# Quantise phase with a bf16 exponent source and a reordered Vector-engine tail; weight rounding split across two engines; job-mask set-up moved into the first job

A Trainium2 kernel in raw Bass, reviewed for correctness before it was run.

## The reference

~~~python
import numpy as np
import jax
import jax.numpy as jnp
def _softmax(x, axis=-1):
    return jax.nn.softmax(x, axis=axis)
def _gelu(x):
    return jax.nn.gelu(x, approximate=True)
def _silu(x):
    return jax.nn.silu(x)
def _sigmoid(x):
    return jax.nn.sigmoid(x)
def _layernorm(x, axis=-1, eps=1e-05):
    m = jnp.mean(x, axis=axis, keepdims=True)
    v = jnp.var(x, axis=axis, keepdims=True)
    return (x - m) / jnp.sqrt(v + eps)
def _scatter_add(tgt, idx, src, axis=0):
    return tgt.at[idx].add(src)
def _segment_sum(src, seg, n):
    return jax.ops.segment_sum(src, seg, n)
kernel_name = 'mk_flamingo_gated_d1_seqx_r4_8c2ff1'
def setup_inputs(seed: int=0):
    np.random.seed(seed)
    _w = jnp.asarray
    def _rec_inputs():
        import jax
        import jax.numpy as jnp
        _rk = jax.random.key(seed)
        x = -0.000125 + 0.9999 * jax.random.normal(jax.random.fold_in(_rk, 1), (4, 512, 512), jnp.float32)
        _lenS = 512 - jax.random.randint(jax.random.fold_in(_rk, 7), (4,), 0, max(1, 512 // 4) + 1, jnp.int32)
        _lenS2 = 512 - jax.random.randint(jax.random.fold_in(_rk, 8), (4,), 0, max(1, 512 // 4) + 1, jnp.int32)
        itok_BxS_13_99985 = jax.random.randint(jax.random.fold_in(_rk, 11), (4, 512), 13, 99986, jnp.int32)
        _ctx_2048P = jax.random.normal(jax.random.fold_in(_rk, 12), (4, 16, 512), jnp.float32)
        _ctx_2048c = jax.random.dirichlet(jax.random.fold_in(_rk, 512), 0.3 * jnp.ones((16,), jnp.float32), (4, 512))
        _ctx_2048t = jnp.einsum('bsk,bkd->bsd', _ctx_2048c, _ctx_2048P)
        _ctx_2048t = _ctx_2048t * jax.lax.rsqrt(jnp.mean(jnp.square(_ctx_2048t)) + 1e-12) * 0.953939
        ctx_2048 = 6.82029e-06 + 0.0200006 * (_ctx_2048t + 0.3 * jax.random.normal(jax.random.fold_in(_rk, 612), (4, 512, 512), jnp.float32))
        _g = jax.random.normal(jax.random.fold_in(_rk, 9001), (2, 1), jnp.float32)
        _g = jnp.sign(_g) * jnp.maximum(jnp.abs(_g), 1.0) + (_g == 0) * 1.0
        g_xattn = _g[0]
        g_ffn = _g[1]
        return (x, itok_BxS_13_99985, ctx_2048, g_xattn, g_ffn)
    x, itok_BxS_13_99985, ctx_2048, g_xattn, g_ffn = _rec_inputs()
    def _L0_xattn_setup():
        import jax, jax.numpy as jnp
        import numpy as np
        B, S, D = (4, 1024, 512)
        E = 4
        F = 2048 // E
        VOCAB = 25000
        key = jax.random.key(seed)
        k1, k2, k3, k4, k5 = jax.random.split(key, 5)
        hidden_states = jax.random.normal(k1, (B, S, D), dtype=jnp.float32)
        token_ids = jax.random.randint(k2, (B, S), 0, VOCAB, dtype=jnp.int64)
        Wg = jax.random.normal(k3, (E, F, D), dtype=jnp.float32) * 0.02
        Wu = jax.random.normal(k4, (E, F, D), dtype=jnp.float32) * 0.02
        Wd = jax.random.normal(k5, (E, D, F), dtype=jnp.float32) * 0.02
        return {'hidden_states': hidden_states, 'token_ids': token_ids, 'Wg': Wg, 'Wu': Wu, 'Wd': Wd}
    _L0_xattn_all = _L0_xattn_setup()
    _L0_xattn_in = {k: v for k, v in _L0_xattn_all.items() if k in ()}
    del _L0_xattn_all
    def _L0_ffn_setup():
        import jax, jax.numpy as jnp
        import numpy as np
        E4M3_MAX = 448.0
        def _quant_e4m3(t):
            amax = jnp.max(jnp.abs(t)).astype(jnp.float32)
            scale = jnp.maximum(amax / E4M3_MAX, 1e-12)
            fp8 = (t.astype(jnp.float32) / scale).astype(jnp.float8_e4m3fn)
            return (fp8, scale)
        def _scaled_mm(a_fp8, b_fp8, sa, sb):
            acc = jnp.matmul(a_fp8.astype(jnp.float32), b_fp8.astype(jnp.float32))
            return (acc * (sa * sb)).astype(jnp.bfloat16)
        key = jax.random.key(seed)
        k1, k2 = jax.random.split(key)
        x = jax.random.normal(k1, (4, 512, 512), dtype=jnp.bfloat16)
        weight = (jax.random.normal(k2, (512, 512), dtype=jnp.bfloat16) * 0.02).astype(jnp.bfloat16)
        return {'x': x, 'weight': weight}
    _L0_ffn_all = _L0_ffn_setup()
    _L0_ffn_in = {k: v for k, v in _L0_ffn_all.items() if k in ('weight',)}
    del _L0_ffn_all
    return {'x': x, 'itok_BxS_13_99985': itok_BxS_13_99985, 'ctx_2048': ctx_2048, 'g_xattn': g_xattn, 'g_ffn': g_ffn, 'L0_ffn_weight': _L0_ffn_in['weight']}
def reference(x, itok_BxS_13_99985, ctx_2048, g_xattn, g_ffn, L0_ffn_weight):
    import jax
    import jax.numpy as jnp
    def _L0_xattn_ref(hidden_states, token_ids, Wg, Wu, Wd):
        import jax, jax.numpy as jnp
        import numpy as np
        B, S, D = (4, 1024, 512)
        E = 4
        F = 2048 // E
        VOCAB = 25000
        tokens_per_expert = VOCAB // E
        tid = jnp.clip(token_ids, 0, VOCAB - 1)
        expert_ids = jnp.minimum(tid // tokens_per_expert, E - 1)
        out = jnp.zeros_like(hidden_states)
        for e in range(E):
            g = jax.nn.silu(jnp.einsum('bsd,fd->bsf', hidden_states, Wg[e]))
            u = jnp.einsum('bsd,fd->bsf', hidden_states, Wu[e])
            y = jnp.einsum('bsf,df->bsd', g * u, Wd[e])
            out = jnp.where((expert_ids == e)[..., None], y, out)
        return out
    def _L0_ffn_ref(x, weight):
        import jax, jax.numpy as jnp
        import numpy as np
        E4M3_MAX = 448.0
        def _quant_e4m3(t):
            amax = jnp.max(jnp.abs(t)).astype(jnp.float32)
            scale = jnp.maximum(amax / E4M3_MAX, 1e-12)
            fp8 = (t.astype(jnp.float32) / scale).astype(jnp.float8_e4m3fn)
            return (fp8, scale)
        def _scaled_mm(a_fp8, b_fp8, sa, sb):
            acc = jnp.matmul(a_fp8.astype(jnp.float32), b_fp8.astype(jnp.float32))
            return (acc * (sa * sb)).astype(jnp.bfloat16)
        w_fp8, w_scale = _quant_e4m3(weight)
        x2d = x.reshape(-1, x.shape[-1])
        x_fp8, x_scale = _quant_e4m3(x2d)
        out2d = _scaled_mm(x_fp8, w_fp8.T, x_scale, w_scale)
        return out2d.reshape(*x.shape[:-1], out2d.shape[-1])
    x = x + jnp.tanh(g_xattn[0]) * _L0_xattn_ref(_layernorm(x, axis=-1), itok_BxS_13_99985, ctx_2048, ctx_2048, ctx_2048)
    x = x + jnp.tanh(g_ffn[0]) * _L0_ffn_ref(_layernorm(x, axis=-1), L0_ffn_weight)
    return x
_drawn_inputs = setup_inputs
def setup_inputs(seed=0):
    import zlib
    import numpy as np
    out = dict(_drawn_inputs(seed))
    spreads = {}
    factors = {}
    for name, (base, spread) in spreads.items():
        noise = np.random.default_rng([zlib.crc32(name.encode()), seed]).standard_normal(out[name].shape)
        drawn = base * np.exp(spread * noise) if base else spread * noise
        out[name] = jnp.asarray(drawn.astype(out[name].dtype))
    for name, factor in factors.items():
        out[name] = (out[name] * factor).astype(out[name].dtype)
    return out
~~~

## The kernel before

This version passed the check below.

Parts that the change does not touch are left out, as marked.

~~~python
from contextlib import ExitStack
import concourse.bass as bass
from concourse import mybir
ALU = mybir.AluOpType
ACT = mybir.ActivationFunctionType
AX = mybir.AxisListType
F32 = mybir.dt.float32
F16 = mybir.dt.float16
BF16 = mybir.dt.bfloat16
I32 = mybir.dt.int32
I16 = mybir.dt.int16
P = 128
VOCAB = 25000
EPS = 1e-5
H_SHIFT = 10
EXP_MASK = 0x7F800000
ONE = 1 << 23
BIAS = 127
ROW_MIN, ROW_MAX = 34, 104
NB = 4
E4M3_MAX = 448.0
def gated_experts_kernel(nc, x, ids, ctx_t, g_x, g_f, wf_t, out):
    T, D = x.shape
    E = ctx_t.shape[0]
    K = D // P
    TILES = T // P
    JOBS = TILES + E - 1
    C = ids.shape[1]
    PER = VOCAB // E
    assert ids.shape == (P, C) and P * C == T and D * 4 == 2048
    with ExitStack() as stack:
        def sb(name, shape, dt):
            return stack.enter_context(nc.sbuf_tensor(name, shape, dt))
        def psum(name, shape, dt):
            return stack.enter_context(nc.psum_tensor(name, shape, dt))
        def sem(name):
            return stack.enter_context(nc.semaphore(name))
# ... lines 38 to 71 left out
        bound = sb("bound", [P, E], F32)
        job_e = sb("job_e", [P, JOBS], F32)
        job_slot = sb("job_slot", [P, JOBS], F32)
        slot_e = sb("slot_e", [P, JOBS], F32)
        mask = sb("mask", [P, JOBS], F32)
        job_expert_i = sb("job_expert_i", [1, JOBS], I32)
        job_tile_i = sb("job_tile_i", [1, JOBS], I32)
        g_s = sb("g_s", [P, 2], F32)
        tg = sb("tg", [P, 2], F32)
        row_sq = sb("row_sq", [P, E], F32)
        half_i = sb("half_i", [P, E], I32)
        half_f = sb("half_f", [P, E], F32)
        w_bits = sb("w_bits", [P, E, 4], I32)
        job_is = sb("job_is", [P, E, JOBS], F32)
        table_loaded = sb("table_loaded", [P, 1], F32)
        job_of = sb("job_of", [P, E, JOBS], F32)
        job_inv_a = sb("job_inv_a", [P, JOBS], F32)
        job_z_mul = sb("job_z_mul", [P, JOBS], F32)
        job_mul = sb("job_mul", [P, JOBS], F32)
        diag = sb("diag", [P, P], F32)
        wf_max = sb("wf_max", [P, 2], F32)
# ... lines 93 to 96 left out
        x_scale = sb("x_scale", [P, 1], F32)
        x_inv = sb("x_inv", [P, 1], F32)
        out_scale = sb("out_scale", [P, 1], F32)
        x1 = sb("x1", [P, TILES * D], F32)
        w32 = sb("w32", [P, E * K * D], F32)
        h2 = w32
        w_hi = sb("w_hi", [P, E * K * D], F16)
        w_lo = sb("w_lo", [P, E * K * D], F16)
        hT_hi = sb("hT_hi", [P, TILES * D], F16)
# ... lines 106 to 114 left out
        rstd1 = sb("rstd1", [P, 1], F32)
        nmr1 = sb("nmr1", [P, 1], F32)
        bn2 = sb("bn2", [P, 6], F32)
        mv2 = sb("mv2", [P, 2], F32)
        var2 = sb("var2", [P, 1], F32)
        rstd2 = sb("rstd2", [P, 1], F32)
        nmr2 = sb("nmr2", [P, 1], F32)
        wf = sb("wf", [P, K * D], BF16)
        wf_v = sb("wf_v", [P, K * D], F32)
        wf_e = sb("wf_e", [P, K * D], BF16)
        wf_m = sb("wf_m", [P, K * D], BF16)
        wf_q = sb("wf_q", [P, K * D], BF16)
        v_vt = w_hi[:, :].bitcast(F32)
        v = v_vt[:, 0:NB * D].rearrange("p (b d) -> p b d", b=NB)
        vt = v_vt[:, NB * D:2 * NB * D].rearrange("p (b d) -> p b d", b=NB)
        ve = sb("ve", [P, NB, D], BF16)
        vm = sb("vm", [P, NB, D], BF16)
        q8 = sb("q8", [P, NB, D], BF16)
        qT = sb("qT", [P, NB, D], BF16)
        y8 = sb("y8", [P, NB, D], BF16)
        a_ps = psum("a_ps", [P, D], F32)
        y_ps = psum("y_ps", [P, D], F32)
        hT_ps = psum("hT_ps", [P, D], F32)
        zT_ps = psum("zT_ps", [P, D], F32)
        r_ps = psum("r_ps", [P, 512], F32)
        c_ps = psum("c_ps", [P, 512], F32)
        n_ps = psum("n_ps", [P, 512], F32)
# ... lines 142 to 144 left out
        NQ = len(qT_ps)
        base_ps = r_ps[:, 0:E]
        start_ps = c_ps[:, 64:64 + E + 1]
        sort_ps = c_ps[:, 0:TILES]
        ids_loaded, g_loaded, wf_loaded = sem("ids_loaded"), sem("g_loaded"), sem("wf_loaded")
        w_loaded = [sem(f"w_loaded{e}") for e in range(E)]
        x_gathered = [sem(f"x_gathered{i}") for i in range(TILES)]
        stored = sem("stored")
        pool_const, pool_fill = sem("pool_const"), sem("pool_fill")
        route = sem("route")
        sums_done, sort_done = sem("sums_done"), sem("sort_done")
        onehot_done = sem("onehot_done")
        tokens_ready, jobs_ready = sem("tokens_ready"), sem("jobs_ready")
        tanh_done = sem("tanh_done")
        squares_done, norms_done, norms_read = sem("squares_done"), sem("norms_done"), sem("norms_read")
        w_scales, job_scales = sem("w_scales"), sem("job_scales")
        wf_step, wf_max_done, wf_scaled = sem("wf_step"), sem("wf_max_done"), sem("wf_scaled")
        nmr1_done, nmr2_done = sem("nmr1_done"), sem("nmr2_done")
        w_hi_done, w_lo_done = sem("w_hi_done"), sem("w_lo_done")
        bn1_done, mv1_done, var1_done, rstd1_done = sem("bn1_done"), sem("mv1_done"), sem("var1_done"), sem("rstd1_done")
        bn2_done, mv2_done, var2_done, rstd2_done = sem("bn2_done"), sem("mv2_done"), sem("var2_done"), sem("rstd2_done")
        h_done, hT_done = sem("h_done"), sem("hT_done")
        hT_hi_done, hT_lo_done = sem("hT_hi_done"), sem("hT_lo_done")
        a_done, silu_done, z_done, zT_done = sem("a_done"), sem("silu_done"), sem("z_done"), sem("zT_done")
        zT_hi_done, zT_lo_done, y_done, x1_done = sem("zT_hi_done"), sem("zT_lo_done"), sem("y_done"), sem("x1_done")
        h2_done, rmax_done = sem("h2_done"), sem("rmax_done")
        wfv_done, wfe_done, wfm_done, wft_done, wfq_done = (sem("wfv_done"), sem("wfe_done"), sem("wfm_done"),
                                                            sem("wft_done"), sem("wfq_done"))
        xm_step, xmax_done = sem("xm_step"), sem("xmax_done")
        v_done, ve_done, vm_done, vt_done = sem("v_done"), sem("ve_done"), sem("vm_done"), sem("vt_done")
        q8_done = [sem(f"q8_done{i}") for i in range(TILES)]
        qT_done, qT_copied, f_done, y8_done, out_done = (sem("qT_done"), sem("qT_copied"), sem("f_done"),
                                                         sem("y8_done"), sem("out_done"))
        M_OFF = 64 - BIAS
        SCALES = [(-1, BIAS + 15 - M_OFF),
# ... lines 180 to 182 left out
        S_W, INV_A, Z_MUL, INV_Y = range(4)
        def w_scale(e, n):
            return w_bits[:, e, n:n + 1].bitcast(F32)
        def chunk(t, i, k):
            return t[:, bass.ds(i * D + k * P, P)]
        def block_of(t, i):
            return t[:, bass.ds(i * D, D)]
        def w_block(t, e, k):
            return t[:, bass.ds(e * (K * D) + k * D, D)]
        STORE_LAG = 4
        def on_pool(i):
            return i % 4 != 3
        block = stack.enter_context(nc.Block())
# ... lines 196 to 206 left out
        def _(pool):
# ... lines 208 to 226 left out
            pool.iota(iota_job[:, :], [[1, JOBS]], base=0, channel_multiplier=0,
                      allow_small_or_imprecise_dtypes=True).then_inc(pool_const, 1)
            pool.iota(iota_slot[:, :], [[P, JOBS]], base=0, channel_multiplier=1,
                      allow_small_or_imprecise_dtypes=True).then_inc(pool_const, 1)
            pool.affine_select(out=ident[:, :], in_=ident[:, :], compare_op=ALU.not_equal, fill=1.0, base=0,
# ... lines 232 to 234 left out
            for n, (coef, off) in enumerate(SCALES):
                pool.memset(scale_coef[:, n:n + 1], float(coef))
                ins = pool.memset(scale_off[:, n:n + 1], float(off * ONE))
            ins.then_inc(pool_const, 1)
            pool.memset(ones_f[:, :], 1.0).then_inc(pool_const, 1)
            pool.wait_ge(pool_const, 12)
            pool.tensor_copy(ident_bf[:, :], ident[:, :]).then_inc(pool_const, 1)
            def gather(i):
                pool.indirect_dma_start(block_of(x1, i), None, x,
                                        bass.IndirectOffsetOnAxis(ap=token_of[:, i:i + 1], axis=0),
                                        bounds_check=T - 1).then_inc(x_gathered[i], 16)
# ... lines 246 to 259 left out
            def store_tile(i):
                pool.wait_ge(out_done, i + 1)
                pool.indirect_dma_start(out, bass.IndirectOffsetOnAxis(ap=token_of[:, i:i + 1], axis=0),
                                        block_of(x1, i), None, bounds_check=T - 1).then_inc(stored, 16)
            def job(j):
                if not isinstance(j, int) or j + 2 < TILES:
# ... lines 266 to 270 left out
            for i in range(TILES):
                gather(i)
                if i in after_gather:
                    rstd_first(after_gather[i])
            for j in range(1, E + 1):
                job(j)
            with pool.Fori(E + 1, TILES - 2) as j:
                job(j)
            for j in range(TILES - 2, TILES + E):
                job(j)
                if j == JOBS - 2:
                    pool.wait_ge(wfm_done, 1)
                if JOBS - 2 <= j < JOBS:
                    for k in range((j - JOBS + 2) * K // 2, (j - JOBS + 3) * K // 2):
                        cols = slice(k * D, (k + 1) * D)
                        pool.tensor_tensor(wf_v[:, cols], wf_v[:, cols], wf_m[:, cols], ALU.add).then_inc(wft_done, 1)
                        pool.wait_ge(wft_done, k + 1)
                        pool.tensor_tensor(wf_q[:, cols], wf_v[:, cols], wf_m[:, cols], ALU.subtract)\
                            .then_inc(wfq_done, 1)
            for i in range(TILES):
                if on_pool(i):
                    pool.wait_ge(vt_done, i + 1)
                    if i >= NB:
                        pool.wait_ge(qT_done, i - NB + 1)
                    pool.tensor_tensor(q8[:, i % NB, :], vt[:, i % NB, :], vm[:, i % NB, :], ALU.subtract)\
                        .then_inc(q8_done[i], 1)
                if i >= STORE_LAG:
# ... lines 298 to 302 left out
        def _(pe):
# ... lines 304 to 308 left out
            def row_norms(e, k):
                if k == 0 and e > 0:
                    pe.wait_ge(norms_read, e)
                pe.wait_ge(squares_done, K * e + k + 1)
# ... lines 313 to 325 left out
            def transpose_h(i):
# ... lines 327 to 329 left out
                mm.then_inc(hT_done, 1)
            def product(ps, lhs_hi, lhs_lo, expert, lo_ready, first=None):
                for k in range(K):
                    if first is not None:
                        pe.wait_ge(w_hi_done, K * first + k + 1)
                    pe.matmul(ps, lhs_hi(k), w_block(w_hi, expert, k), start=(k == 0), stop=False)
                if first is not None:
                    lo_ready()
                    for k in range(K):
# ... lines 339 to 349 left out
            def up(j, tile, expert):
# ... lines 351 to 356 left out
                product(a_ps[:, :], lambda k: chunk(hT_hi, tile, k), lambda k: chunk(hT_lo, tile, k), expert,
                        lo_ready, j if isinstance(j, int) and j < E else None).then_inc(a_done, 1)
            def down(j, expert):
                pe.wait_ge(zT_hi_done, j + 1)
# ... lines 361 to 373 left out
            def job(j):
                tile, expert = tile_of(j), expert_of(j)
                up(j, tile, expert)
                if not isinstance(j, int) or j + 1 < TILES:
                    transpose_h(j + 1)
                if isinstance(j, int) and j == 1:
                    for k in range(K):
                        row_norms(2, k)
                if not isinstance(j, int) or j > 0:
                    down(j - 1, expert_of(j - 1))
                transpose_z(j)
                if isinstance(j, int) and j == 1:
                    for k in range(K):
                        row_norms(3, k)
# ... lines 388 to 394 left out
            with pe.Fori(E, TILES - 2, 2) as j:
                job(j)
                job(j + 1)
            for j in range(TILES - 2, JOBS):
                job(j)
                if j == TILES - 1:
                    pe.wait_ge(pool_const, 12)
                    pe.wait_ge(wf_step, 2)
                    pe.matmul(m_ps[:, 0:P], ones_f[:, :], diag[:, :], start=True, stop=True).then_inc(wf_max_done, 1)
            down(JOBS - 1, expert_of(JOBS - 1))
            pe.wait_ge(xm_step, 2)
            pe.matmul(m_ps[:, P:2 * P], ones_f[:, :], diag[:, :], start=True, stop=True).then_inc(xmax_done, 1)
            def transpose_q(i):
                pe.wait_ge(q8_done[i], 1)
                if i >= NQ:
                    pe.wait_ge(qT_copied, i - NQ + 1)
                for k in range(K):
                    mm = pe.transpose(qT_ps[i % NQ][:, k * P:(k + 1) * P], q8[:, i % NB, k * P:(k + 1) * P],
                                      ident_bf[:, :])
                mm.then_inc(qT_done, 1)
            pe.wait_ge(pool_const, 13)
            pe.wait_ge(wfq_done, K)
            transpose_q(0)
            for i in range(TILES):
                if i + 1 < TILES:
                    transpose_q(i + 1)
                pe.wait_ge(qT_copied, i + 1)
                if i >= NB:
                    pe.wait_ge(y8_done, i - NB + 1)
                for k in range(K):
                    mm = pe.matmul(f_ps[i % NB][:, :], qT[:, i % NB, k * P:(k + 1) * P], wf_q[:, k * D:(k + 1) * D],
                                   start=(k == 0), stop=(k == K - 1))
                mm.then_inc(f_done, 1)
        @block.scalar
        def _(act):
# ... lines 430 to 433 left out
            def hT_high(i):
                act.wait_ge(hT_done, i + 1)
                act.activation(block_of(hT_hi, i), hT_ps[:, :], ACT.Copy).then_inc(hT_hi_done, 1)
            def squares(e, chunks=range(K)):
                act.wait_ge(w_loaded[e], 16)
# ... lines 439 to 441 left out
            def w_high(e, chunks=range(K)):
                act.wait_ge(w_scales, e + 1)
                for k in chunks:
                    act.activation(w_block(w_hi, e, k), w_block(w32, e, k), ACT.Copy, scale=w_scale(e, S_W))\
                        .then_inc(w_hi_done, 1)
            def norm_first(i):
                act.wait_ge(nmr1_done, i + 1)
                if not isinstance(i, int) or i > 0:
                    act.wait_ge(hT_done, i)
                act.activation(h[:, :], block_of(x1, i), ACT.Identity, bias=nmr1[:, :], scale=rstd1[:, :])\
                    .then_inc(h_done, 1)
            def norm_second(i):
                act.wait_ge(nmr2_done, i + 1)
                act.activation(block_of(h2, i), block_of(x1, i), ACT.Identity, bias=nmr2[:, :], scale=rstd2[:, :])\
                    .then_inc(h2_done, 1)
            def silu(j):
                act.wait_ge(a_done, j + 1)
                if isinstance(j, int) and j < E:
                    act.wait_ge(job_scales, 2 if j == 0 else 3 * (j + 1))
                if not isinstance(j, int) or j > 0:
# ... lines 462 to 468 left out
            def job(j):
                fixed = isinstance(j, int)
                if not fixed or j < JOBS:
                    silu(j)
                if not fixed or j + 1 < TILES:
                    hT_high(j + 1)
                if fixed and j == 0:
                    squares(2, range(2))
                if fixed and j == 1:
                    squares(3)
                if fixed and 1 <= j and j + 1 < E:
                    w_high(j + 1, range(2))
                if not fixed or j > E:
                    norm_second(j - E - 1)
                if not fixed or j < JOBS:
                    zT_high(j)
                if fixed and j == 0:
                    squares(2, range(2, K))
                if fixed and 1 <= j and j + 1 < E:
                    w_high(j + 1, range(2, K))
                if not fixed or j + 2 < TILES:
                    norm_first(j + 2)
            squares(0)
            act.wait_ge(g_loaded, 32)
            act.activation(tg[:, :], g_s[:, :], ACT.Tanh).then_inc(tanh_done, 1)
            w_high(0)
            squares(1, range(1))
# ... lines 496 to 501 left out
                job(j)
                if j == E:
                    act.wait_ge(w_lo_done, K * E)
            with act.Fori(E + 1, TILES - 2) as j:
                job(j)
            for j in range(TILES - 2, TILES + E + 1):
                job(j)
                if j == TILES:
                    act.wait_ge(wf_scaled, 1)
                    act.activation(wf_v[:, :], wf[:, :], ACT.Copy, scale=wf_inv[:, :]).then_inc(wfv_done, 1)
            def scaled(i):
                if i >= NB:
                    act.wait_ge(vt_done, i - NB + 1)
                act.activation(v[:, i % NB, :], block_of(h2, i), ACT.Copy, scale=x_inv[:, :]).then_inc(v_done, 1)
            def copy_qT(i):
                act.wait_ge(qT_done, i + 1)
                if i >= NB:
                    act.wait_ge(f_done, i - NB + 1)
                act.activation(qT[:, i % NB, :], qT_ps[i % NQ][:, 0:D], ACT.Copy).then_inc(qT_copied, 1)
            def to_bf16(i):
                act.wait_ge(f_done, i + 1)
                if i >= NB:
                    act.wait_ge(out_done, i - NB + 1)
                act.activation(y8[:, i % NB, :], f_ps[i % NB][:, :], ACT.Copy, scale=out_scale[:, :])\
                    .then_inc(y8_done, 1)
            act.wait_ge(xm_step, 5)
            V_AHEAD, Y_BEHIND = 3, 1
# ... lines 529 to 538 left out
        def _(dve):
            step = [0]
            def routed(ins):
                step[0] += 1
                ins.then_inc(route, 1)
# ... lines 544 to 546 left out
            for e in range(1, E):
                ins = dve.tensor_scalar(reach[:, e, :], ids_s[:, :], float(e * PER), None, ALU.is_ge)
            routed(ins)
            routed(dve.tensor_tensor(member[:, :, :], reach[:, 0:E, :], reach[:, 1:E + 1, :], ALU.subtract))
            routed(dve.tensor_tensor_scan(count[:, :], scan_one[:, :], member[:, :, :].rearrange("p e c -> p (e c)"),
                                          0.0, ALU.mult, ALU.add))
            routed(dve.tensor_copy(row_cum[:, 1:E + 1], count[:, C - 1:E * C:C]))
            dve.wait_ge(sums_done, 1)
            routed(dve.tensor_tensor(place[:, :, :], count[:, :].rearrange("p (e c) -> p e c", e=E),
                                     base_ps.unsqueeze(2).to_broadcast([P, E, C]), ALU.add))
            routed(dve.tensor_tensor(place[:, :, :], place[:, :, :], member[:, :, :], ALU.mult))
            routed(dve.tensor_reduce(slot_f[:, :], place[:, :, :].rearrange("p e c -> p c e"), AX.X, ALU.add))
            routed(dve.tensor_scalar(slot_i[:, :], slot_f[:, :], -1.0, None, ALU.add))
            dve.tensor_scalar(q_i[:, :], slot_i[:, :], P - 1, None, ALU.bitwise_and)
            routed(dve.tensor_scalar(tile_i[:, :], slot_i[:, :], P.bit_length() - 1, None, ALU.logical_shift_right))
            dve.tensor_copy(q_h[:, :], q_i[:, :])
            routed(dve.tensor_copy(tile_f[:, :], tile_i[:, :]))
            dve.wait_ge(pool_const, 5)
            routed(dve.tensor_tensor(hit[:, :, :], iota_tile[:, :, :],
                                     tile_f[:, :].unsqueeze(2).to_broadcast([P, C, TILES]), ALU.is_equal))
            dve.tensor_tensor(pick[:, :, :], hit[:, :, :], token_no[:, :].unsqueeze(2).to_broadcast([P, C, TILES]),
                              ALU.mult)
            for c in range(0, C, 4):
# ... lines 570 to 574 left out
            def w_scaling(e):
# ... lines 576 to 584 left out
                dve.scalar_tensor_tensor(out=w_bits[:, e, :], in0=scale_coef[:, :], scalar=half_f[:, e:e + 1],
                                         in1=scale_off[:, :], op0=ALU.mult, op1=ALU.add).then_inc(w_scales, 1)
                dve.wait_ge(w_scales, e + 1)
            dve.wait_ge(sums_done, 2)
# ... lines 589 to 597 left out
            for e in range(2, E):
                routed(dve.scalar_tensor_tensor(out=job_e[:, :], in0=iota_job[:, :], scalar=bound[:, e:e + 1],
                                                in1=job_e[:, :], op0=ALU.is_ge, op1=ALU.add))
            dve.tensor_copy(job_expert_i[:, :], job_e[0:1, :]).then_inc(jobs_ready, 1)
            dve.tensor_tensor(job_tile_i[:, :], iota_job[0:1, :], job_e[0:1, :], ALU.subtract).then_inc(jobs_ready, 1)
            w_scaling(0)
            for e in range(E):
                ins = dve.tensor_scalar(job_is[:, e, :], job_e[:, :], float(e), None, ALU.is_equal)
            routed(ins)
            def job_tables(e, tables=((job_inv_a, job_is, INV_A), (job_z_mul, job_is, Z_MUL),
                                      (job_mul, job_of, INV_Y))):
                if e > 0:
# ... lines 610 to 617 left out
            job_tables(0, ((job_inv_a, job_is, INV_A), (job_z_mul, job_is, Z_MUL)))
            def w_low(e, chunks=range(K)):
                for k in chunks:
                    dve.wait_ge(w_hi_done, K * e + k + 1)
# ... lines 622 to 624 left out
            def stats_first(i):
                if isinstance(i, int):
                    dve.wait_ge(x_gathered[i], 16)
                dve.bn_stats(bn1[:, :], block_of(x1, i)).then_inc(bn1_done, 1)
                dve.wait_ge(bn1_done, i + 1)
                if not isinstance(i, int) or i > 0:
                    dve.wait_ge(nmr1_done, i)
            def var_first(i):
                dve.bn_aggr(mv1[:, :], bn1[:, :]).then_inc(mv1_done, 1)
                dve.wait_ge(mv1_done, i + 1)
                dve.tensor_scalar(var1[:, :], mv1[:, 1:2], EPS, 0.25 ** H_SHIFT, ALU.add, ALU.mult)\
                    .then_inc(var1_done, 1)
            def shift_first(i):
# ... lines 638 to 640 left out
                dve.scalar_tensor_tensor(out=nmr1[:, :], in0=mv1[:, 0:1], scalar=-1.0, in1=rstd1[:, :],
                                         op0=ALU.mult, op1=ALU.mult).then_inc(nmr1_done, 1)
            def hT_low(i):
                dve.wait_ge(hT_hi_done, i + 1)
                dve.tensor_tensor(block_of(hT_lo, i), hT_ps[:, :], block_of(hT_hi, i), ALU.subtract)\
                    .then_inc(hT_lo_done, 1)
            def z_of(j):
# ... lines 648 to 650 left out
                dve.scalar_tensor_tensor(out=z[:, :], in0=a_ps[:, :], scalar=job_z_mul[:, bass.ds(j, 1)],
                                         in1=sg[:, :], op0=ALU.mult, op1=ALU.mult).then_inc(z_done, 1)
            def zT_low(j):
                dve.wait_ge(zT_hi_done, j + 1)
                dve.tensor_tensor(zT_lo[:, :], zT_ps[:, :], zT_hi[:, :], ALU.subtract).then_inc(zT_lo_done, 1)
            def add_y(j):
                tile = dve.value_load(job_tile_i[0:1, bass.ds(j, 1)], min_val=0, max_val=TILES - 1)
                dve.wait_ge(y_done, j + 1)
                if not isinstance(j, int) or j > 0:
                    dve.wait_ge(x1_done, j)
                dve.scalar_tensor_tensor(out=block_of(x1, tile), in0=y_ps[:, :], scalar=job_mul[:, bass.ds(j, 1)],
                                         in1=block_of(x1, tile), op0=ALU.mult, op1=ALU.add).then_inc(x1_done, 1)
            def stats_second(i):
                dve.wait_ge(x1_done, i + E)
                dve.bn_stats(bn2[:, :], block_of(x1, i)).then_inc(bn2_done, 1)
                dve.wait_ge(bn2_done, i + 1)
                if not isinstance(i, int) or i > 0:
                    dve.wait_ge(nmr2_done, i)
            def var_second(i):
                dve.bn_aggr(mv2[:, :], bn2[:, :]).then_inc(mv2_done, 1)
                dve.wait_ge(mv2_done, i + 1)
                dve.tensor_scalar(var2[:, :], mv2[:, 1:2], EPS, None, ALU.add).then_inc(var2_done, 1)
            def shift_second(i):
                dve.wait_ge(rstd2_done, i + 1)
                if not isinstance(i, int) or i > 0:
                    dve.wait_ge(h2_done, i)
                dve.scalar_tensor_tensor(out=nmr2[:, :], in0=mv2[:, 0:1], scalar=-1.0, in1=rstd2[:, :],
                                         op0=ALU.mult, op1=ALU.mult).then_inc(nmr2_done, 1)
            def max_second(i):
                dve.wait_ge(h2_done, i + 1)
                dve.tensor_reduce(rmax[:, bass.ds(i, 1)], block_of(h2, i), AX.X, ALU.max, apply_absolute_value=True)\
                    .then_inc(rmax_done, 1)
            def job(j):
                fixed = isinstance(j, int)
                if not fixed or 0 < j < TILES - 2:
                    stats_first(j + 2)
                if not fixed or j < JOBS:
                    z_of(j)
                if fixed and 1 <= j and j + 1 < E:
                    w_scaling(j + 1)
                if not fixed or 0 < j < TILES - 2:
                    var_first(j + 2)
                if not fixed or j + 1 < TILES:
                    hT_low(j + 1)
                if fixed and j == 0:
                    w_low(1, range(2, K))
                if fixed and 1 <= j and j + 1 < E:
                    job_tables(j + 1)
                    w_low(j + 1, range(2))
                if not fixed or j > E:
                    shift_second(j - E - 1)
                if not fixed or j > E + 1:
                    max_second(j - E - 2)
                if not fixed or 1 <= j <= JOBS:
                    add_y(j - 1)
                if not fixed or j + 2 < TILES:
                    shift_first(j + 2)
                if fixed and 1 <= j and j + 1 < E:
                    w_low(j + 1, range(2, K))
                if not fixed or E <= j < TILES + E:
                    stats_second(j - E)
                if not fixed or j < JOBS:
                    zT_low(j)
                if not fixed or E <= j < TILES + E:
                    var_second(j - E)
            def masks():
                routed(dve.scalar_tensor_tensor(out=job_slot[:, :], in0=job_e[:, :], scalar=-float(P),
                                                in1=iota_slot[:, :], op0=ALU.mult, op1=ALU.add))
                routed(dve.tensor_scalar(slot_e[:, :], job_slot[:, :], start[:, 1:2], None, ALU.is_ge))
                for e in range(2, E):
                    routed(dve.scalar_tensor_tensor(out=slot_e[:, :], in0=job_slot[:, :], scalar=start[:, e:e + 1],
                                                    in1=slot_e[:, :], op0=ALU.is_ge, op1=ALU.add))
                routed(dve.tensor_tensor(mask[:, :], slot_e[:, :], job_e[:, :], ALU.is_equal))
                dve.wait_ge(tanh_done, 1)
                routed(dve.tensor_scalar(mask[:, :], mask[:, :], tg[:, 0:1], None, ALU.mult))
                routed(dve.tensor_tensor(job_of[:, :, :], job_is[:, :, :],
                                         mask[:, :].unsqueeze(1).to_broadcast([P, E, JOBS]), ALU.mult))
                job_tables(0, ((job_mul, job_of, INV_Y),))
                job_tables(1)
            w_low(0, [0])
            stats_first(0)
            var_first(0)
            w_low(0, [1])
            shift_first(0)
            w_low(0, [2])
            stats_first(1)
            w_low(0, [3])
            var_first(1)
            w_scaling(1)
            shift_first(1)
            hT_low(0)
            stats_first(2)
            masks()
            var_first(2)
            w_low(1, range(2))
            for j in range(E + 2):
                job(j)
            for i in range(E + 4, TILES):
                dve.wait_ge(x_gathered[i], 16)
            with dve.Fori(E + 2, TILES - 2) as j:
                job(j)
            for j in range(TILES - 2, TILES + E + 1):
                job(j)
                if j == TILES - 2:
                    dve.wait_ge(wf_loaded, 16)
                    dve.tensor_reduce(wf_max[:, 0:1], wf[:, :], AX.X, ALU.max, apply_absolute_value=True)\
                        .then_inc(wf_step, 1)
                    dve.wait_ge(wf_step, 1)
                    dve.tensor_scalar(diag[:, :], ident[:, :], wf_max[:, 0:1], None, ALU.mult).then_inc(wf_step, 1)
                if j == TILES - 1:
                    dve.wait_ge(wf_max_done, 1)
                    routed(dve.tensor_reduce(wf_max[:, 1:2], m_ps[:, 0:P], AX.X, ALU.max))
                    routed(dve.tensor_scalar(wf_scale[:, :], wf_max[:, 1:2], 1.0 / E4M3_MAX, 1e-12, ALU.mult, ALU.max))
                    dve.reciprocal(wf_inv[:, :], wf_scale[:, :]).then_inc(wf_scaled, 1)
                if j == TILES:
                    dve.wait_ge(wfv_done, 1)
                    dve.tensor_scalar(wf_e[:, :].bitcast(I16), wf_v[:, :].bitcast(I16)[:, 1::2], EXP_MASK >> 16, None,
                                      ALU.bitwise_and).then_inc(wfe_done, 1)
                    dve.wait_ge(wfe_done, 1)
                    dve.tensor_scalar(wf_m[:, :], wf_e[:, :], 2.0 ** -6, 1.5 * 2.0 ** 20, ALU.max, ALU.mult)\
                        .then_inc(wfm_done, 1)
            max_second(TILES - 1)
            dve.wait_ge(rmax_done, TILES)
            dve.tensor_reduce(xmax[:, 0:1], rmax[:, :], AX.X, ALU.max).then_inc(xm_step, 1)
            dve.wait_ge(xm_step, 1)
            dve.tensor_scalar(diag[:, :], ident[:, :], xmax[:, 0:1], None, ALU.mult).then_inc(xm_step, 1)
            dve.wait_ge(xmax_done, 1)
            dve.tensor_reduce(xmax[:, 1:2], m_ps[:, P:2 * P], AX.X, ALU.max).then_inc(xm_step, 1)
            dve.wait_ge(xm_step, 3)
            routed(dve.tensor_scalar(x_scale[:, :], xmax[:, 1:2], 1.0 / E4M3_MAX, 1e-12, ALU.mult, ALU.max))
            dve.reciprocal(x_inv[:, :], x_scale[:, :]).then_inc(xm_step, 1)
            dve.tensor_tensor(out_scale[:, :], x_scale[:, :], wf_scale[:, :], ALU.mult).then_inc(xm_step, 1)
            def grid(i):
                b = i % NB
                dve.wait_ge(v_done, i + 1)
                dve.tensor_scalar(ve[:, b, :].bitcast(I16), v[:, b, :].bitcast(I16)[:, 1::2], EXP_MASK >> 16, None,
                                  ALU.bitwise_and).then_inc(ve_done, 1)
                dve.wait_ge(ve_done, i + 1)
                if i >= NB:
                    dve.wait_ge(q8_done[i - NB], 1)
                dve.tensor_scalar(vm[:, b, :], ve[:, b, :], 2.0 ** -6, 1.5 * 2.0 ** 20, ALU.max, ALU.mult)\
                    .then_inc(vm_done, 1)
            def shifted(i):
                b = i % NB
                dve.wait_ge(vm_done, i + 1)
                dve.tensor_tensor(vt[:, b, :], v[:, b, :], vm[:, b, :], ALU.add).then_inc(vt_done, 1)
            def rounded(i):
                b = i % NB
                dve.wait_ge(vt_done, i + 1)
                if i >= NB:
                    dve.wait_ge(qT_done, i - NB + 1)
                dve.tensor_tensor(q8[:, b, :], vt[:, b, :], vm[:, b, :], ALU.subtract).then_inc(q8_done[i], 1)
            def finish(i):
                dve.wait_ge(y8_done, i + 1)
                dve.scalar_tensor_tensor(out=block_of(x1, i), in0=y8[:, i % NB, :], scalar=tg[:, 1:2],
                                         in1=block_of(x1, i), op0=ALU.mult, op1=ALU.add).then_inc(out_done, 1)
            OUT_BEHIND = 3
            for i in range(TILES + OUT_BEHIND):
                if i < TILES:
                    grid(i)
                    shifted(i)
                    if not on_pool(i):
                        rounded(i)
                if i >= OUT_BEHIND:
                    finish(i - OUT_BEHIND)
def kernel(**inputs):
    import numpy as _np
    import concourse.bacc as _bacc
    from concourse import mybir as _mybir
    from concourse.bass_utils import run_bass_kernel_spmd as _run
    nc = _bacc.Bacc("TRN2", target_bir_lowering=False, num_devices=1)
    a = {k: _np.asarray(v) for k, v in inputs.items()}
    B, S, D = a["x"].shape
    arrays = {
        "in_x": _np.ascontiguousarray(a["x"].reshape(B * S, D)),
        "in_ids": _np.ascontiguousarray(a["itok_BxS_13_99985"].reshape(P, B * S // P)),
        "in_ctx_t": _np.ascontiguousarray(a["ctx_2048"].transpose(0, 2, 1)),
        "in_g_x": _np.ascontiguousarray(a["g_xattn"].reshape(1)),
# ... lines 829 to 831 left out
    args = [nc.dram_tensor(n, v.shape, _mybir.dt.from_np(v.dtype), kind="ExternalInput").ap()
            for n, v in arrays.items()]
    args.append(nc.dram_tensor("out_0", (B * S, D), _mybir.dt.float32, kind="ExternalOutput").ap())
# ... lines 835 to 838 left out
~~~

## The change

The change shortens the Vector engine's work at both ends of the kernel. The scaled activation `v` becomes a bf16 tensor used only to extract exponents, while the fp32 sum `vt` is formed directly from `h2 * x_inv + vm` in one instruction, and the exponent step runs one tile ahead. Half of the fp8 weight rounding moves from GpSimd to the Vector engine. `masks()` leaves the prologue and runs after the first `z_of`, so that the first job's product starts sooner.

~~~diff
--- before.py
+++ after.py
@@ -123,11 +123,10 @@
         wf_v = sb("wf_v", [P, K * D], F32)
         wf_e = sb("wf_e", [P, K * D], BF16)
         wf_m = sb("wf_m", [P, K * D], BF16)
         wf_q = sb("wf_q", [P, K * D], BF16)
-        v_vt = w_hi[:, :].bitcast(F32)
-        v = v_vt[:, 0:NB * D].rearrange("p (b d) -> p b d", b=NB)
-        vt = v_vt[:, NB * D:2 * NB * D].rearrange("p (b d) -> p b d", b=NB)
+        v = sb("v", [P, NB, D], BF16)
+        vt = w_hi[:, :].bitcast(F32)[:, 0:NB * D].rearrange("p (b d) -> p b d", b=NB)
         ve = sb("ve", [P, NB, D], BF16)
         vm = sb("vm", [P, NB, D], BF16)
         q8 = sb("q8", [P, NB, D], BF16)
         qT = sb("qT", [P, NB, D], BF16)
@@ -157,8 +156,9 @@
         tokens_ready, jobs_ready = sem("tokens_ready"), sem("jobs_ready")
         tanh_done = sem("tanh_done")
         squares_done, norms_done, norms_read = sem("squares_done"), sem("norms_done"), sem("norms_read")
         w_scales, job_scales = sem("w_scales"), sem("job_scales")
+        wfs_done = sem("wfs_done")
         wf_step, wf_max_done, wf_scaled = sem("wf_step"), sem("wf_max_done"), sem("wf_scaled")
         nmr1_done, nmr2_done = sem("nmr1_done"), sem("nmr2_done")
         w_hi_done, w_lo_done = sem("w_hi_done"), sem("w_lo_done")
         bn1_done, mv1_done, var1_done, rstd1_done = sem("bn1_done"), sem("mv1_done"), sem("var1_done"), sem("rstd1_done")
@@ -279,10 +279,9 @@
             for j in range(TILES - 2, TILES + E):
                 job(j)
                 if j == JOBS - 2:
                     pool.wait_ge(wfm_done, 1)
-                if JOBS - 2 <= j < JOBS:
-                    for k in range((j - JOBS + 2) * K // 2, (j - JOBS + 3) * K // 2):
+                    for k in range(K // 2):
                         cols = slice(k * D, (k + 1) * D)
                         pool.tensor_tensor(wf_v[:, cols], wf_v[:, cols], wf_m[:, cols], ALU.add).then_inc(wft_done, 1)
                         pool.wait_ge(wft_done, k + 1)
                         pool.tensor_tensor(wf_q[:, cols], wf_v[:, cols], wf_m[:, cols], ALU.subtract)\
@@ -412,9 +411,10 @@
                     mm = pe.transpose(qT_ps[i % NQ][:, k * P:(k + 1) * P], q8[:, i % NB, k * P:(k + 1) * P],
                                       ident_bf[:, :])
                 mm.then_inc(qT_done, 1)
             pe.wait_ge(pool_const, 13)
-            pe.wait_ge(wfq_done, K)
+            pe.wait_ge(wfq_done, K // 2)
+            pe.wait_ge(wfs_done, 2)
             transpose_q(0)
             for i in range(TILES):
                 if i + 1 < TILES:
                     transpose_q(i + 1)
@@ -510,9 +510,9 @@
                     act.wait_ge(wf_scaled, 1)
                     act.activation(wf_v[:, :], wf[:, :], ACT.Copy, scale=wf_inv[:, :]).then_inc(wfv_done, 1)
             def scaled(i):
                 if i >= NB:
-                    act.wait_ge(vt_done, i - NB + 1)
+                    act.wait_ge(ve_done, i - NB + 1)
                 act.activation(v[:, i % NB, :], block_of(h2, i), ACT.Copy, scale=x_inv[:, :]).then_inc(v_done, 1)
             def copy_qT(i):
                 act.wait_ge(qT_done, i + 1)
                 if i >= NB:
@@ -679,14 +679,30 @@
             def max_second(i):
                 dve.wait_ge(h2_done, i + 1)
                 dve.tensor_reduce(rmax[:, bass.ds(i, 1)], block_of(h2, i), AX.X, ALU.max, apply_absolute_value=True)\
                     .then_inc(rmax_done, 1)
+            def masks():
+                routed(dve.scalar_tensor_tensor(out=job_slot[:, :], in0=job_e[:, :], scalar=-float(P),
+                                                in1=iota_slot[:, :], op0=ALU.mult, op1=ALU.add))
+                routed(dve.tensor_scalar(slot_e[:, :], job_slot[:, :], start[:, 1:2], None, ALU.is_ge))
+                for e in range(2, E):
+                    routed(dve.scalar_tensor_tensor(out=slot_e[:, :], in0=job_slot[:, :], scalar=start[:, e:e + 1],
+                                                    in1=slot_e[:, :], op0=ALU.is_ge, op1=ALU.add))
+                routed(dve.tensor_tensor(mask[:, :], slot_e[:, :], job_e[:, :], ALU.is_equal))
+                dve.wait_ge(tanh_done, 1)
+                routed(dve.tensor_scalar(mask[:, :], mask[:, :], tg[:, 0:1], None, ALU.mult))
+                routed(dve.tensor_tensor(job_of[:, :, :], job_is[:, :, :],
+                                         mask[:, :].unsqueeze(1).to_broadcast([P, E, JOBS]), ALU.mult))
+                job_tables(0, ((job_mul, job_of, INV_Y),))
+                job_tables(1)
             def job(j):
                 fixed = isinstance(j, int)
                 if not fixed or 0 < j < TILES - 2:
                     stats_first(j + 2)
                 if not fixed or j < JOBS:
                     z_of(j)
+                if fixed and j == 0:
+                    masks()
                 if fixed and 1 <= j and j + 1 < E:
                     w_scaling(j + 1)
                 if not fixed or 0 < j < TILES - 2:
                     var_first(j + 2)
@@ -712,22 +728,8 @@
                 if not fixed or j < JOBS:
                     zT_low(j)
                 if not fixed or E <= j < TILES + E:
                     var_second(j - E)
-            def masks():
-                routed(dve.scalar_tensor_tensor(out=job_slot[:, :], in0=job_e[:, :], scalar=-float(P),
-                                                in1=iota_slot[:, :], op0=ALU.mult, op1=ALU.add))
-                routed(dve.tensor_scalar(slot_e[:, :], job_slot[:, :], start[:, 1:2], None, ALU.is_ge))
-                for e in range(2, E):
-                    routed(dve.scalar_tensor_tensor(out=slot_e[:, :], in0=job_slot[:, :], scalar=start[:, e:e + 1],
-                                                    in1=slot_e[:, :], op0=ALU.is_ge, op1=ALU.add))
-                routed(dve.tensor_tensor(mask[:, :], slot_e[:, :], job_e[:, :], ALU.is_equal))
-                dve.wait_ge(tanh_done, 1)
-                routed(dve.tensor_scalar(mask[:, :], mask[:, :], tg[:, 0:1], None, ALU.mult))
-                routed(dve.tensor_tensor(job_of[:, :, :], job_is[:, :, :],
-                                         mask[:, :].unsqueeze(1).to_broadcast([P, E, JOBS]), ALU.mult))
-                job_tables(0, ((job_mul, job_of, INV_Y),))
-                job_tables(1)
             w_low(0, [0])
             stats_first(0)
             var_first(0)
             w_low(0, [1])
@@ -739,11 +741,11 @@
             w_scaling(1)
             shift_first(1)
             hT_low(0)
             stats_first(2)
-            masks()
+            w_low(1, range(1))
             var_first(2)
-            w_low(1, range(2))
+            w_low(1, range(1, 2))
             for j in range(E + 2):
                 job(j)
             for i in range(E + 4, TILES):
                 dve.wait_ge(x_gathered[i], 16)
@@ -768,8 +770,14 @@
                                       ALU.bitwise_and).then_inc(wfe_done, 1)
                     dve.wait_ge(wfe_done, 1)
                     dve.tensor_scalar(wf_m[:, :], wf_e[:, :], 2.0 ** -6, 1.5 * 2.0 ** 20, ALU.max, ALU.mult)\
                         .then_inc(wfm_done, 1)
+                if j == JOBS - 2:
+                    cols = slice(K // 2 * D, K * D)
+                    dve.wait_ge(wfm_done, 1)
+                    dve.tensor_tensor(wf_v[:, cols], wf_v[:, cols], wf_m[:, cols], ALU.add).then_inc(wfs_done, 1)
+                    dve.wait_ge(wfs_done, 1)
+                    dve.tensor_tensor(wf_q[:, cols], wf_v[:, cols], wf_m[:, cols], ALU.subtract).then_inc(wfs_done, 1)
             max_second(TILES - 1)
             dve.wait_ge(rmax_done, TILES)
             dve.tensor_reduce(xmax[:, 0:1], rmax[:, :], AX.X, ALU.max).then_inc(xm_step, 1)
             dve.wait_ge(xm_step, 1)
@@ -779,22 +787,27 @@
             dve.wait_ge(xm_step, 3)
             routed(dve.tensor_scalar(x_scale[:, :], xmax[:, 1:2], 1.0 / E4M3_MAX, 1e-12, ALU.mult, ALU.max))
             dve.reciprocal(x_inv[:, :], x_scale[:, :]).then_inc(xm_step, 1)
             dve.tensor_tensor(out_scale[:, :], x_scale[:, :], wf_scale[:, :], ALU.mult).then_inc(xm_step, 1)
+            def exponents(i):
+                b = i % NB
+                dve.wait_ge(v_done, i + 1)
+                if i >= NB:
+                    dve.wait_ge(vm_done, i - NB + 1)
+                dve.tensor_scalar(ve[:, b, :].bitcast(I16), v[:, b, :].bitcast(I16), EXP_MASK >> 16, None,
+                                  ALU.bitwise_and).then_inc(ve_done, 1)
             def grid(i):
                 b = i % NB
-                dve.wait_ge(v_done, i + 1)
-                dve.tensor_scalar(ve[:, b, :].bitcast(I16), v[:, b, :].bitcast(I16)[:, 1::2], EXP_MASK >> 16, None,
-                                  ALU.bitwise_and).then_inc(ve_done, 1)
                 dve.wait_ge(ve_done, i + 1)
                 if i >= NB:
                     dve.wait_ge(q8_done[i - NB], 1)
                 dve.tensor_scalar(vm[:, b, :], ve[:, b, :], 2.0 ** -6, 1.5 * 2.0 ** 20, ALU.max, ALU.mult)\
                     .then_inc(vm_done, 1)
             def shifted(i):
                 b = i % NB
                 dve.wait_ge(vm_done, i + 1)
-                dve.tensor_tensor(vt[:, b, :], v[:, b, :], vm[:, b, :], ALU.add).then_inc(vt_done, 1)
+                dve.scalar_tensor_tensor(out=vt[:, b, :], in0=block_of(h2, i), scalar=x_inv[:, :], in1=vm[:, b, :],
+                                         op0=ALU.mult, op1=ALU.add).then_inc(vt_done, 1)
             def rounded(i):
                 b = i % NB
                 dve.wait_ge(vt_done, i + 1)
                 if i >= NB:
@@ -804,16 +817,21 @@
                 dve.wait_ge(y8_done, i + 1)
                 dve.scalar_tensor_tensor(out=block_of(x1, i), in0=y8[:, i % NB, :], scalar=tg[:, 1:2],
                                          in1=block_of(x1, i), op0=ALU.mult, op1=ALU.add).then_inc(out_done, 1)
             OUT_BEHIND = 3
+            exponents(0)
+            grid(0)
             for i in range(TILES + OUT_BEHIND):
+                if i + 1 < TILES:
+                    exponents(i + 1)
                 if i < TILES:
-                    grid(i)
                     shifted(i)
-                    if not on_pool(i):
-                        rounded(i)
+                if i + 1 < TILES:
+                    grid(i + 1)
                 if i >= OUT_BEHIND:
                     finish(i - OUT_BEHIND)
+                if i < TILES and not on_pool(i):
+                    rounded(i)
 def kernel(**inputs):
     import numpy as _np
     import concourse.bacc as _bacc
     from concourse import mybir as _mybir
~~~

## The check

The check is the build for the chip, then a run in the instruction-level simulator with its race detector on. The run must end, and the outputs must be finite and agree with the reference within bounds. The ways it can end:

A. it passes
B. a data race: two accesses to the same memory (SBUF, PSUM or DRAM) that nothing orders, a PSUM bank conflict among them
C. a semaphore race: a wait that different increments can meet, or an increment or clear that is not ordered with a wait and can change what the wait sees
D. deadlock or hang: instructions wait on each other for ever, whether the build finds the cycle, the simulator stops, or the run times out
E. NaN or inf turns up in an output or on the way
F. wrong values: finite, but they differ from the reference by more than the check allows
G. a read of memory that was never written or still holds another tile's data, or an access out of bounds
H. the build refuses the kernel: no space, an operand or instruction that the hardware rules do not allow, or a check of the builder such as low-precision accumulation
I. the chip stops the program with an error

## The review, before the run

TILES = 16, E = 4, K = 4, JOBS = 19, NB = 4.

**Numerics of bf16 `v`.** The exponent now comes from a rounded value. It differs only for |v| in [2^k(1 − 2^-9), 2^k), which rounds up to 2^k. The old grid step there is 2^(k-4) and gives 16 steps; the new step is 2^(k-3) and gives 8. Both produce 2^k. Tiny values still meet the 2^-6 floor. `vt` is built from fp32 `h2` and fp32 `x_inv`, so the rounded value stays that of the fp32 product. The 0x7F80 mask fits I16, and BF16 to I16 keeps the shape, so dropping `[:, 1::2]` is right.

**`x_inv` read on the engine that wrote it.** The Trainium skill's page on VectorE says a same-engine read after write needs a semaphore. `shifted(0)` follows `exponents(0)`, which waits on `v_done`. ScalarE raises `v_done` only after `act.wait_ge(xm_step, 5)`, and the reciprocal is increment 4. Ordered. `h2` is covered by the `h2_done` waits in `max_second`.

**Rings of four.**
- `v`: its only reader is now `exponents`. `scaled(i)` waits `ve_done >= i-3`, which is `exponents(i-4)`. Safe.
- `ve`: `exponents(i)` waits `vm_done >= i-3`, so `grid(i-4)` has read it. Safe.
- `vm` and `vt`: `grid(i)` waits `q8_done[i - NB]`, whose instruction reads both, and `shifted(i)` follows `grid(i)` in program order. Safe.
- `q8`: both writers still wait `qT_done >= i-3`.
- `vt` over `w_hi`: every `up` and `down` product precedes `xmax_done` on the PE, and DVE waits for that.

**Deadlock in the tail.** At trip n DVE runs `exponents(n+1)`, `shifted(n)`, `grid(n+1)`, `finish(n-3)`, `rounded(n)`.
- With V_AHEAD = 3, `scaled(n+1)` needs at most earlier ScalarE work up to tile n-2, whose `q8` inputs come from trip n-2 or before.
- `grid(n+1)` needs `q8_done[n-3]`.
- `finish(n-3)` needs `f(n-3)`, which follows `transpose_q(n-2)` on the PE. If tile n-2 is rounded on DVE, that was trip n-2.
- Moving `rounded(n)` behind `finish(n-3)` therefore closes no cycle. For n = 3, `finish(0)` needs only tiles 0 and 1. For n = 15, `finish(12)` needs tile 13.
- GpSimd's `store_tile(i-4)` waits for a `finish` in trip i-1, which needs no later `q8` than `q8(i-3)`, already issued.

**Weight rounding.** The GpSimd loop sits inside `if j == JOBS - 2`, so it runs once with k = 0, 1: `wft_done` and `wfq_done` reach 2. DVE does columns 1024:2048 with two `wfs_done` increments and a wait between them. The PE waits for `K // 2` = 2 and `wfs_done` 2. The columns are disjoint, and both engines start after `wfm_done`, which follows the exponent read of `wf_v`.

**`masks()` in job 0.**
- `silu(0)` needs `job_scales` 2, raised before the prologue, and that also covers `z_of(0)`'s read of `job_z_mul` through `silu_done`.
- `silu(1)` needs 6: 2 + 1 + 3, complete inside DVE's `job(0)`.
- `add_y(0)` runs in job 1 after `z_of(1)`, hence after count 6.
- `w_scaling(1)` still precedes `job_tables(1)`. `z_of(j)` followed by `job_tables(j+1)` is the existing pattern of jobs 1 and 2.
- `masks` runs only for integer j == 0, so the `route` counts stay static.
- `z_of`'s own wait lines are not shown; a wait there for `job_scales` 3 would hang, but `silu_done` makes one unnecessary.

**Prologue.** `w_low(1, range(1))` now precedes `var_first(2)`. It waits for `w_hi_done` 5, which depends on `w_scaling(1)`, already issued, and on no tile-2 value. Chunk order, and so the `w_lo_done` counts, are the same.

**Space.** `v` adds 4 KiB per partition. The visible large tensors plus `h`, `sg`, `z` and the `zT` pair come to about 184 KiB. Routing tables may add 10 to 16 KiB, against the roughly 208 KiB usable per the skill's SBUF page.

The place deserving the least trust is the reordered DVE tail loop, where three rings and four engines meet; the counts close. The SBUF total and the hidden waits are the residual risk.

A 88%, B 3%, C 1%, D 3%, E 0.5%, F 1.5%, G 0.5%, H 2%, I 0.5%.

Forecast: A

## The result

The version passed the check.

## Which parts matter

Each of these was run through the same check:

- the change without its part at lines 283 to 416 (from `if JOBS - 2 <= j < JOBS:`) of the kernel before: gave wrong values ("output 0 (4, 512, 512): relative error 2.671e+05 (under 2e-2 is asked for); farthest at (2, 472, 26): -1428382.5 for 2.9455344676971436")
- the change without its part at lines 743 to 772 (from `masks()`) of the kernel before: failed with a data race ("RaceCondition: Single-core race (core 0) / READ(job_mul) without proper synchronization with prior op WRITE(job_mul) which is DVE instruction #84, but this READ is only synchronized with DVE instructions through #83. / Prior Instruction I-2898 : DVE TensorScalarPtr wait:S[route]>=36 out=[dt.float32@job_mul_set:[[19, 128], [1, 19]]] in=[dt.float32@job_of_set:[[76, 128], [1, 19]], dt.float32@w_bits_set+3:[[16, 128], [1, 1]]] op0=AluOpType.mult reverse0=False op1=AluOpType.bypass reverse1=False apply_transpose=False is_tensor_scalar_addr=False is_scalar_ten")
- the change without its part at lines 783 to 816 (from `def grid(i):`) of the kernel before: was refused by the build ("AssertionError: tensor_scalar free size mismatch: AP[0] has 512 elements per partition, AP[1] has 256 elements per partition /   line 843, in kernel: gated_experts_kernel(nc, *args) /   line 538, in gated_experts_kernel: @block.vector")

## Why

**Weight rounding has one writer per column.** GpSimd now takes `for k in range(K // 2)`, columns 0 to 1023. DVE takes `cols = slice(K // 2 * D, K * D)`, columns 1024 to 2047. Both start behind `wfm_done`. The PE waits for both with `pe.wait_ge(wfq_done, K // 2)` and `pe.wait_ge(wfs_done, 2)`.

The run without the GpSimd and PE part decides how much this matters. GpSimd then rounds all four chunks while DVE still does its half, and the output has a relative error of 2.671e+05. The add works in place on `wf_v`, so a second add gives the scaled weight plus `2m`. Subtracting `m` once leaves a term of the size of `m`, up to 1.5·2^20·2^8. That arithmetic is a reading of the code. The report names values, not a race.

**`masks()` may run only once.** The `job_scales` counts waited for are absolute. By the printed waits, `job_scales` is 2 after the prologue tables and 6 after `masks()`, which is what `silu(1)` needs. `add_y(0)` runs in `job(1)`, behind `z_of(1)`.

The run without the prologue and weight-block part keeps the prologue call beside the new call in `job(0)`. It failed with a race on `job_mul`: the read was "only synchronized with DVE instructions through #83" and the write was #84. The likely reading is that the first call already satisfied the counts the second call's readers wait for. Which read was caught is not shown.

That run also lacked DVE's half of the weights, so the PE's wait on `wfs_done` had no increments. The race was reported instead.

**The dtype and the slice changed together.** `v` is now BF16, so its I16 view has 512 elements per row and the `[:, 1::2]` had to go. With the old `grid` kept, the build refused: 512 elements against 256.

**Taking exponents from a rounded `v` is harmless.** Rounding moves the exponent only when |v| lies in [2^k(1 − 2^-9), 2^k). For k > -6 the old step there is 2^(k-4) and the new one 2^(k-3); otherwise the 2^-6 floor gives both the same step. Both round to 2^k. The value being rounded is `h2 * x_inv` in fp32, not the bf16 `v`. Had `shifted` added `vm` to the bf16 `v`, each value would be rounded twice; not run.

**The rings.**
- `v` is read only by `exponents`, and `scaled(i)` waits for `ve_done` at i − 3.
- `ve` is freed by `dve.wait_ge(vm_done, i - NB + 1)`.
- `vm` and `vt` are freed by `q8_done[i - NB]`, since that subtraction reads both.
- `x_inv` is the fourth of five `xm_step` increments. ScalarE waits for 5 before `scaled`, and `exponents(0)` waits on `v_done`, so DVE's first `shifted` is ordered behind its own reciprocal.

**The reordered tail ends.** In trip n, `finish(n-3)` stands before `rounded(n)`. The PE issues `transpose_q(n-2)` before the product of tile n − 3. If DVE rounds tile n − 2, that was in trip n − 2, so this wait of `finish` does not point forward.

**Not settled.** No run removes a ring wait, the tail order or the `w_low(1, ...)` split by itself. Only the pass of the whole supports those. The wait lines in `job_tables` and `z_of` are left out above.

## On a chip

The simulator pass does not show the speed gain. By the Trainium skill's SBUF page, a Vector instruction with two SBUF inputs and a GpSimd instruction that reads SBUF lock each other out, so the two halves of the weight rounding may partly serialise on a chip. Nothing shown tests whether the chip rounds `v` to bf16, or rounds between the two operations of `scalar_tensor_tensor`, exactly as the simulator does.

## The review in hindsight

The forecast was right. The deciding step was counting each moved piece against its waits: "`wft_done` and `wfq_done` reach 2", two `wfs_done` increments, and "`silu(1)` needs 6: 2 + 1 + 3".

The runs with a part left out bear on the same places. Rounding a column on both engines gives wrong values. The run that kept a second `masks()` call gave a race on `job_mul`. The old `[:, 1::2]` on a BF16 `v` is refused, which supports the review's "dropping `[:, 1::2]` is right".

The review called the reordered tail the place of least trust. No run with a part left out isolates the ring waits or the order within the tail, so that ranking is neither confirmed nor refuted. The binade argument for the bf16 exponent was worked with numbers and agrees with the pass. The space estimate rested partly on guessed sizes, and the build accepted the kernel.

## What to carry to other kernels

When in-place work is split between engines, check that every column has exactly one writer and that the consumer waits on both semaphores; a column rounded twice here gave finite but enormous errors. When a set-up block with absolute semaphore counts is moved, check that the old call is gone, since a second call can find its waits already met. When a tensor's dtype narrows, recheck every bitcast view and strided slice of it.
